# A change to a kernel

A Trainium2 kernel in raw Bass. Each change is traced through the code before it is run; then its result is given, and at the end why.

## The inputs

From the reference program:

~~~python
kernel_name = 'mk_seq_preln_d1_jaxref_r8_38cda3'
_drawn_inputs = setup_inputs
def setup_inputs(seed: int=0):
    np.random.seed(seed)
    _w = jnp.asarray
    def _L0_attn_setup():
        import jax, jax.numpy as jnp
        import numpy as np
        HEADS, D_MODEL, D_V = (16, 128, 64)
        D_K = D_MODEL // HEADS
        key = jax.random.key(seed)
        k1, k2, k3, k4, k5 = jax.random.split(key, 5)
        B, T = (2, 256)
        s = 1.0 / np.sqrt(D_MODEL)
        return {'x': jax.random.normal(k1, (B, T, D_MODEL), dtype=jnp.float32), 'Wq': jax.random.normal(k2, (D_MODEL, HEADS * D_K), dtype=jnp.float32) * s, 'Wk': jax.random.normal(k3, (D_MODEL, HEADS * D_K), dtype=jnp.float32) * s, 'Wv': jax.random.normal(k4, (D_MODEL, HEADS * D_V), dtype=jnp.float32) * s, 'Wo': jax.random.normal(k5, (HEADS * D_V, D_MODEL), dtype=jnp.float32) * (1.0 / np.sqrt(HEADS * D_V))}
    _L0_attn_in = _L0_attn_setup()
    def _L0_ffn_setup():
        import jax, jax.numpy as jnp
        import numpy as np
        NUM_EXPERTS = 8
        EXPERT_CAPACITY = 2.0
        key = jax.random.key(seed)
        k1, k2, k3, k4 = jax.random.split(key, 4)
        B, T, C, H, E = (4, 512, 128, 512, NUM_EXPERTS)
        x = jax.random.normal(k1, (B, T, C), jnp.float32)
        gate_w = jax.random.normal(k2, (C, E), jnp.float32) * 0.02
        w1 = jax.random.normal(k3, (E, C, H), jnp.float32) * 0.02
        w2 = jax.random.normal(k4, (E, H, C), jnp.float32) * 0.02
        return {'x': x, 'gate_w': gate_w, 'w1': w1, 'w2': w2}
    _L0_ffn_in = _L0_ffn_setup()
    _d = {'L0_attn_x': _L0_attn_in['x'], 'L0_attn_Wq': _L0_attn_in['Wq'], 'L0_attn_Wk': _L0_attn_in['Wk'], 'L0_attn_Wv': _L0_attn_in['Wv'], 'L0_attn_Wo': _L0_attn_in['Wo'], 'L0_ffn_gate_w': _L0_ffn_in['gate_w'], 'L0_ffn_w1': _L0_ffn_in['w1'], 'L0_ffn_w2': _L0_ffn_in['w2']}
    _x0 = _d['L0_attn_x']
    _d['L0_attn_x'] = jax.random.normal(jax.random.fold_in(jax.random.key(seed), 1), (16, 256, 128), dtype=_x0.dtype)
    del _x0
    return _d
def setup_inputs(seed=0):
    import zlib
    import numpy as np
    out = dict(_drawn_inputs(seed))
    spreads = {}
    factors = {'L0_ffn_gate_w': 5.358, 'L0_ffn_w1': 4.79, 'L0_ffn_w2': 4.711}
    for name, (base, spread) in spreads.items():
        noise = np.random.default_rng([zlib.crc32(name.encode()), seed]).standard_normal(out[name].shape)
        drawn = base * np.exp(spread * noise) if base else spread * noise
        out[name] = jnp.asarray(drawn.astype(out[name].dtype))
    for name, factor in factors.items():
        out[name] = (out[name] * factor).astype(out[name].dtype)
    return out
~~~

## The kernel

This version passes the check below. Parts that the changes do not touch are left out, as marked.

~~~python
import numpy as np
import concourse.bass as bass
from concourse import mybir
from contextlib import ExitStack
F32 = mybir.dt.float32
F32R = mybir.dt.float32r
BF16 = mybir.dt.bfloat16
U32 = mybir.dt.uint32
ALU = mybir.AluOpType
ACT = mybir.ActivationFunctionType
AX = mybir.AxisListType
P = 128
B, T, D = 16, 256, 128
TB = T // P
H, DK, DV = 16, 8, 64
HG = 4
G = H // HG
ROWS = P // HG
HALF = P // 2
UNITS = B * G
E, FF = 8, 512
CAP = 2 * T // E
# ... lines 23 to 41 left out
OWN = 2
# ... lines 43 to 53 left out
def f32(ap):
    return ap.bitcast(F32)
def block_kernel(nc, x, w_q, w_k, w_v, w_o, gate_w, w1, w2, out):
    x_tiles = x.rearrange("b (t p) d -> p (b t) d", p=P)
    out_tiles = out.rearrange("b (t p) d -> p (b t) d", p=P)
    with ExitStack() as ctx:
# ... lines 60 to 83 left out
        neg_max = sb("neg_max", [P, RING, 2, HG])
        sums = sb("sums", [P, RING, 2, HG])
        inv = sb("inv", [P, RING, 2, HG])
# ... lines 87 to 107 left out
        with ExitStack() as early:
            def sa(name, shape, dt=F32):
                return sb(name, shape, dt, early)
            k_diag_even = sa("k_diag_even", [P, G, HG, T], F32R)
            k_diag = [k_diag_even, sa("k_diag_odd", [P, G, HG, T], F32R)]
            qT = [sa(f"qT{r}", [P, G, T], F32R) for r in range(RING)]
            prob = [sa(f"prob{r}", [P, HG * 3 * P]) for r in range(RING)]
            probn = [sa(f"probn{r}", [P, HG * 3 * P]) for r in range(RING)]
            probT = [sa(f"probT{r}", [P, HG * 3 * P]) for r in range(RING)]
# ... lines 117 to 153 left out
        tok_rows = nc.dram_tensor("tok_rows", [P, CAP], BF16).ap()
        s0_ps = ps("s0_ps", [P, HG, P])
        s1_ps = ps("s1_ps", [P, HG, T])
# ... lines 157 to 171 left out
        own_w_hi, own_w_lo = k_diag[1][:, 0, 0:2, :], k_diag[1][:, 0, 2:4, :]
        own_hi = [k_diag[1][:, 1, 2 * g:2 * g + 2, :] for g in range(OWN)]
# ... lines 174 to 203 left out
        zeroed_own = sem("zeroed_own")
        signs = sem("signs")
        own_w = sem("own_w")
        wv_hi_done = sem("wv_hi_done")
        wv_lo_done = sem("wv_lo_done")
# ... lines 209 to 212 left out
        own_k_done = sem("own_k_done")
        own_ready = sem("own_ready")
        own_keys_ready = sem("own_keys_ready")
# ... lines 216 to 278 left out
        QK_LOADS = 16 * (1 + HG)
        LO, HI = slice(0, HALF), slice(HALF, P)
        Q_HI, Q_LO = (0, q_rows, (0, 1)), (0, q_rows, (2, 3))
        K_HI, K_LO = (1, k_rows, (0, 2)), (1, k_rows, (1, 3))
        def store_rows(engine, b, source, rows):
            w, to, copies = rows
# ... lines 285 to 294 left out
        def at(u, units):
            return isinstance(u, int) and u in units
        block = ctx.enter_context(nc.Block())
        @block.sync
        def _(sp):
            def load_x(i):
                part = slice(XPARTS[i] * TB, XPARTS[i + 1] * TB)
                sp.dma_start(x_all[:, part, :], x_tiles[:, part, :]).then_inc(x_loaded[i], 16)
            def load_rows(b, groups, loaded, heads=range(HG)):
                sp.dma_start(f32(qT[b % RING][:, groups, :]),
                             q_rows[b % RING].rearrange("(j i) r d t -> (i r d) j t", j=G)[:, groups, :]).then_inc(loaded, 16)
                for i in heads:
                    sp.dma_start(f32(k_diag[b % RING][i * ROWS:(i + 1) * ROWS, groups, i, :]),
# ... lines 308 to 315 left out
            for b in range(B):
# ... lines 317 to 325 left out
                if b < RING:
                    sp.wait_ge(zeroed[b], (G - OWN, G)[b])
                await_count(sp, s1_done, G * (b - 1))
                load_rows(b, slice(OWN if b == 0 else 0, G), qk_loaded)
# ... lines 330 to 336 left out
            rows = tok_rows.rearrange("(b e) s -> b (e s)", e=E)
            def store_toks(p):
                part = slice(p * HALF, (p + 1) * HALF)
# ... lines 340 to 342 left out
            def load_toks(i):
                await_count(sp, pick_ready, (i - 1) * LB)
                if i < RING:
                    sp.wait_ge(qk_done, B)
                    sp.wait_ge(xT_done, B)
                    sp.wait_ge(wv_lo_done, 2)
                sp.dma_start(toks[i % RING][:, :, :],
                             bcast(rows[i * LB:(i + 1) * LB, :], 0, P)).then_inc(toks_loaded[i], 16)
# ... lines 351 to 362 left out
                sp.dma_start(out_tiles[:, bass.ds(b * TB, TB), :], x_all[:, bass.ds(b * TB, TB), :]).then_inc(stored, 16)
            sp.wait_ge(stored, 16 * B)
        @block.gpsimd
        def _(pool):
            nc.gpsimd.memset(ident[:, :], 0.0).then_inc(consts, 1)
            nc.gpsimd.memset(ident_bf[:, :], 0.0).then_inc(consts, 1)
            nc.gpsimd.memset(causal[:, :], 0.0).then_inc(consts, 1)
            nc.gpsimd.memset(neg_half[:, :], -0.5)
            nc.gpsimd.memset(eps_sb[:, :], EPS).then_inc(consts, 1)
            pool.wait_ge(consts, 4)
            for m in (ident, ident_bf):
                nc.gpsimd.affine_select(out=m[:, :], in_=m[:, :], compare_op=ALU.not_equal, fill=1.0, base=0,
                                        pattern=[[-1, P]], channel_multiplier=1).then_inc(consts2, 1)
            nc.gpsimd.affine_select(out=causal[:, :], in_=causal[:, :], compare_op=ALU.is_ge, fill=MASKED,
                                    base=0, pattern=[[-1, P]], channel_multiplier=1).then_inc(consts2, 1)
            def mask_shapes():
                nc.gpsimd.memset(causal_halves[:, :, :], 0.0).then_inc(consts, 1)
                nc.gpsimd.memset(low_rows_of[:, :, :], 0.0).then_inc(consts, 1)
                pool.wait_ge(consts, 6)
                pool.wait_ge(consts2, 3)
                nc.gpsimd.affine_select(out=causal_halves[:, :, :], in_=causal_halves[:, :, :], compare_op=ALU.is_ge,
                                        fill=MASKED, base=0, pattern=[[-HALF, 2], [-1, HALF]],
                                        channel_multiplier=1).then_inc(halves, 1)
                for a, base in ((0, -HALF), (1, HALF)):
                    nc.gpsimd.affine_select(out=low_rows_of[:, a, :], in_=low_rows_of[:, a, :], compare_op=ALU.not_equal,
                                            fill=1.0, base=base, pattern=[[-1, P]], channel_multiplier=1).then_inc(halves, 1)
                pool.wait_ge(halves, 3)
            def half_products():
                pool.wait_ge(halves_copied, 2)
                for at in (HALF - 1, P - 1):
                    nc.gpsimd.affine_select(out=half_masks[:, 1, :], in_=half_masks[:, 1, :], compare_op=ALU.not_equal,
                                            fill=MASKED, base=-at, pattern=[[0, HALF]], channel_multiplier=1).then_inc(halves, 1)
                    nc.gpsimd.affine_select(out=half_rows[:, 1, LO], in_=half_rows[:, 1, LO], compare_op=ALU.not_equal,
                                            fill=1.0, base=-at, pattern=[[0, HALF]], channel_multiplier=1).then_inc(halves, 1)
                    nc.gpsimd.affine_select(out=half_rows[:, 1, HI], in_=half_rows[:, 1, HI], compare_op=ALU.not_equal,
                                            fill=0.0, base=-at, pattern=[[0, HALF]], channel_multiplier=1).then_inc(halves, 1)
                    pool.wait_ge(halves, 6 if at < HALF else 9)
            def norm1_scale(b):
                pool.wait_ge(stats1, b + 1)
                nc.gpsimd.tensor_tensor(var1[:, :], mv1[:, :, 1], eps_sb[:, :], ALU.add).then_inc(var1_done, 1)
                pool.wait_ge(var1_done, b + 1)
                nc.gpsimd.tensor_tensor(rstd1[:, :], var1[:, :], neg_half[:, :], ALU.pow).then_inc(rstd1_done, 1)
            def first_scale():
                pool.wait_ge(var1_done, 1)
                nc.gpsimd.tensor_tensor(rstd1[:, :], var1[:, :], neg_half[:, :], ALU.pow).then_inc(rstd1_done, 1)
            def second_norm():
                pool.wait_ge(rstd1_done, 1)
                pool.wait_ge(stats1, 2)
                nc.gpsimd.tensor_tensor(var2[:, :], mv2[:, :, 1], eps_sb[:, :], ALU.add).then_inc(var1_done, 1)
                pool.wait_ge(var1_done, 2)
                nc.gpsimd.tensor_tensor(rstd2[:, :], var2[:, :], neg_half[:, :], ALU.pow).then_inc(rstd1_done, 1)
                pool.wait_ge(rstd1_done, 2)
                pool.wait_ge(xT_done, 1)
                for tb in range(TB):
# ... lines 417 to 422 stand in the diff
                nc.gpsimd.tensor_tensor(wv_lo[:, half], wv_raw[:, half], f32(wv_hi[:, half]), ALU.subtract).then_inc(wv_lo_done, 1)
            def norm_scale(b):
                pool.wait_ge(stats2, b + 1)
                nc.gpsimd.tensor_tensor(var2[:, :], mv2[:, :, 1], eps_sb[:, :], ALU.add).then_inc(var2_done, 1)
                pool.wait_ge(var2_done, b + 1)
                nc.gpsimd.tensor_tensor(rstd2[:, :], var2[:, :], neg_half[:, :], ALU.pow).then_inc(rstd2_done, 1)
            def numbers():
                nc.gpsimd.iota(tok_no[:, :], pattern=[[P, TB]], base=0, channel_multiplier=1,
                               allow_small_or_imprecise_dtypes=True).then_inc(numbered, 1)
                nc.gpsimd.iota(col_no[:, :], pattern=[[1, T]], base=0, channel_multiplier=0,
                               allow_small_or_imprecise_dtypes=True).then_inc(numbered, 1)
            def split_w1(e):
                pool.wait_ge(w1_hi_done, e // 2 + 1)
                nc.gpsimd.tensor_tensor(w1_lo[:, e, :], w1_raw[:, e, :], f32(w1_hi[:, e, :]),
                                        ALU.subtract).then_inc(w1_ready, 1)
            def batch(b, par):
                for j in range(G):
                    u, r = b * G + j, j % RING
                    if j == 1 and has(b + 2, B) and not at(u, (1,)):
                        norm1_scale(b + 2)
                    if j == 0 and has(b - 2, B):
                        norm_scale(b - 2)
                    if has(u, UNITS):
                        pool.wait_ge(inv0, u + 1)
                        await_count(pool, t_done, (u - 1) * 3)
                        nc.gpsimd.tensor_tensor(
                            probn[r][:, 0:HG * P].rearrange("p (i k) -> p i k", i=HG),
                            prob[r][:, 0:HG * P].rearrange("p (i k) -> p i k", i=HG),
                            bcast(inv[:, r, 0, :], 2, P), ALU.mult).then_inc(normed, 1)
                    if has(u, UNITS):
                        pool.wait_ge(inv1, u + 1)
                        nc.gpsimd.tensor_tensor(
                            probn[r][:, HG * P:].rearrange("p (i k) -> p i k", i=HG),
                            prob[r][:, HG * P:].rearrange("p (i k) -> p i k", i=HG),
                            bcast(inv[:, r, 1, :], 2, T), ALU.mult).then_inc(normed, 1)
                    if at(u, (1,)):
                        norm1_scale(2)
                    if at(u, (6,)):
                        numbers()
                    if at(u, SPLIT_UNITS):
                        split_w1(u - SPLIT_UNITS[0])
            mask_shapes()
            first_scale()
            half_products()
# ... lines 467 to 472 stand in the diff
            norm_scale(B - 2)
            for e in range(4, E):
                split_w1(e)
            norm_scale(B - 1)
            for m in range(B):
                parts = y_parts[m // QB % RING]
                pool.wait_ge(y_hi_ready, m + 1)
                nc.gpsimd.tensor_tensor(parts[:, :, m % EP, 1, :], y_sb[m % RING][:, :, :],
                                        f32(parts[:, :, m % EP, 0, :]), ALU.subtract).then_inc(y_lo_ready, 1)
        @block.scalar
        def _(act):
            def zero_keys(r, j, done):
                act.wait_ge(consts, 4)
                nc.scalar.activation(k_diag[r][:, j, :, :].rearrange("p i t -> p (i t)"),
                                     eps_sb[:, 0:1].broadcast_to([P, HG * T]), ACT.Copy, scale=0.0).then_inc(done, 1)
            def split_qk_weights():
                for w in range(2):
                    act.wait_ge(wqk_loaded[w], 16)
                    nc.scalar.activation(wqk_hi[:, w, :], wqk_raw[:, w, :], ACT.Copy,
                                         scale=(DK ** -0.5 if w == 0 else 1.0)).then_inc(w_hi, 1)
            def split_own_keys():
                act.wait_ge(own_done, 2)
                act.wait_ge(signs, 3)
                nc.scalar.activation(own_hi[0][:, 1, :], own_ps[0][1], ACT.Copy, scale=hi_sign[:, 1:2]).then_inc(own_k_hi_done, 1)
            def own_keys():
                act.wait_ge(own_k_done, 1)
                act.wait_ge(zeroed_own, OWN)
                for i in range(2, HG):
                    rows = slice(i * ROWS, (i + 1) * ROWS)
                    last = nc.scalar.activation(k_diag[0][rows, 0, i, :], f32(own_hi[0][rows, 1, :]), ACT.Copy)
                last.then_inc(own_keys_ready, 1)
            def repeat_weights():
                act.wait_ge(w_hi, 2)
                for w in range(2):
                    nc.scalar.activation(own_w_hi[:, w, :].rearrange("p (i r d) -> p i r d", r=4, d=DK),
                                         bcast(f32(wqk_hi[:, w, 0:OWN * HG * DK]).rearrange("p (i d) -> p i d", d=DK), 2, 4),
                                         ACT.Copy).then_inc(own_w, 1)
            def split_norms(b, par, source=misc_ps[0]):
                act.wait_ge(xT_done, b + 1)
                nc.scalar.activation(xT_hi[par][:, :], source[:, 0:T], ACT.Copy).then_inc(xT_hi_done, 1)
            def split_qk(b):
                act.wait_ge(qk_done, b + 1)
                await_count(act, qk_stored, QK_STORES * b)
                nc.scalar.activation(qk_hi[:, :, :], misc_ps[0][:, :].rearrange("p (a t) -> p a t", a=2),
                                     ACT.Copy).then_inc(qk_hi_done, 1)
            def copy_values(w, q, vb, source=misc_ps[0]):
                act.wait_ge(v_done, w + 1)
                await_count(act, ctx_done, w - q - G)
                nc.scalar.activation(v_sb[vb][:, q % 2, (q // 2) * 512:(q // 2 + 1) * 512],
                                     source[:, :], ACT.Copy).then_inc(v_ready, 1)
            def exps(r, block_, scores, keys, first, done):
                for i in range(HG):
                    last = nc.scalar.activation(
                        prob[r][:, first + i * keys:first + (i + 1) * keys], scores[:, i, :], ACT.Exp,
# ... lines 527 to 538 left out
            def split_w1(ep):
                pair = slice(2 * ep, 2 * ep + 2)
# ... lines 541 to 568 left out
            def batch(b, par):
                for j in range(G):
# ... lines 571 to 582 left out
                    if at(u, (63,)):
                        copy_xin(0)
                    if has(u + 1, UNITS):
                        act.wait_ge(max1, u + 2)
                        exps(r1, 1, s1_ps, T, HG * P, exp1)
                    if has(u - 1, UNITS):
                        copy_turned_late(u - 1, rm)
                    if at(u, (63,)):
# ... lines 591 to 595 left out
                    if at(u, (41,)):
                        weights(0)
                    if at(u, W1_UNITS):
                        split_w1(u - W1_UNITS[0])
            act.dma_start(wqk_raw[:, 0, :], w_q).then_inc(wqk_loaded[0], 16)
            zero_keys(0, 0, zeroed_own)
            zero_keys(0, 1, zeroed_own)
            split_qk_weights()
            zero_keys(1, 2, zeroed[1])
            repeat_weights()
            zero_keys(1, 3, zeroed[1])
# ... lines 607 to 611 left out
            own_keys()
# ... lines 613 to 618 left out
            exps(0, 1, s1_ps, T, HG * P, exp1)
# ... lines 620 to 656 left out
                    for b in GATHERED_AFTER.get(n, ()):
                        copy_xin(b)
                elif has(m, B):
                    split_y(m)
        @block.vector
        def _(dve):
            def norm_stats(src, bn, mv, bn_done, bn_count, stats_done):
                nc.vector.memset(holds_wait[:, :], 0.0)
                for tb in range(TB):
                    last = nc.vector.bn_stats(bn[:, tb, :], src(tb))
                last.then_inc(bn_done, 1)
                dve.wait_ge(bn_done, bn_count)
                nc.vector.memset(holds_wait[:, :], 0.0)
                for tb in range(TB):
                    last = nc.vector.bn_aggr(mv[:, tb, :], bn[:, tb, :])
                last.then_inc(stats_done, 1)
            def norm(dst, src, mv, rstd, done):
                for tb in range(TB):
                    last = nc.vector.tensor_scalar(dst[:, tb, :], src(tb), mv[:, tb, 0:1], rstd[:, tb:tb + 1],
                                                   ALU.subtract, ALU.mult)
                last.then_inc(done, 1)
            def split_qk_weights():
                dve.wait_ge(w_hi, 2)
                nc.vector.scalar_tensor_tensor(out=wqk_lo[:, 0, :], in0=wqk_raw[:, 0, :], scalar=DK ** -0.5,
                                               in1=f32(wqk_hi[:, 0, :]), op0=ALU.mult, op1=ALU.subtract).then_inc(w_lo, 1)
                nc.vector.tensor_tensor(wqk_lo[:, 1, :], wqk_raw[:, 1, :], f32(wqk_hi[:, 1, :]),
                                        ALU.subtract).then_inc(w_lo, 1)
            def sign_copies():
                dve.wait_ge(consts2, 1)
                for w, low in enumerate((ident[:, :].rearrange("p (a l c) -> p a l c", a=HG, l=2)[:, :, 1, :],
                                         ident[:, :].rearrange("p (a l c) -> p a l c", a=2 * HG, l=2)[:, :, 1, :])):
                    nc.vector.tensor_reduce(out=is_low[:, w:w + 1], in_=low, axis=AX.XY, op=ALU.add).then_inc(signs, 1)
                dve.wait_ge(signs, 2)
                nc.vector.tensor_scalar(hi_sign[:, :], is_low[:, :], -2.0, 1.0, ALU.mult, ALU.add).then_inc(signs, 1)
            def repeat_weights():
                dve.wait_ge(w_lo, 2)
                for w in range(2):
                    nc.vector.tensor_copy(own_w_lo[:, w, :].rearrange("p (i r d) -> p i r d", r=4, d=DK),
                                          bcast(wqk_lo[:, w, 0:OWN * HG * DK].rearrange("p (i d) -> p i d", d=DK), 2, 4)
                                          ).then_inc(own_w, 1)
            def split_own(g):
                dve.wait_ge(own_done, 2 * g + 1)
                dve.wait_ge(signs, 3)
                nc.vector.tensor_scalar(own_hi[g][:, 0, :], own_ps[g][0], hi_sign[:, 0:1], None, ALU.mult).then_inc(own_q_hi_done, 1)
                if g > 0:
                    dve.wait_ge(own_done, 2 * g + 2)
                    nc.vector.tensor_scalar(own_hi[g][:, 1, :], own_ps[g][1], hi_sign[:, 1:2], None,
                                            ALU.mult).then_inc(own_k_hi_done, 1)
            def own_rows(g):
                dve.wait_ge(own_k_hi_done, g + 1)
                nc.vector.scalar_tensor_tensor(out=own_hi[g][:, 1, :], in0=own_ps[g][1], scalar=is_low[:, 1:2],
                                               in1=f32(own_hi[g][:, 1, :]), op0=ALU.mult, op1=ALU.add).then_inc(own_k_done, 1)
                dve.wait_ge(own_q_hi_done, g + 1)
                nc.vector.scalar_tensor_tensor(out=qT[0][:, g, :], in0=own_ps[g][0], scalar=is_low[:, 0:1],
# ... lines 711 to 717 stand in the diff
            def copy_half_masks():
                for rows, a in ((LO, 0), (HI, 1)):
                    last = nc.vector.tensor_copy(half_masks[rows, :, :], bcast(causal_halves[rows, a, :], 1, 2))
                last.then_inc(halves_copied, 1)
            def copy_half_rows():
                dve.wait_ge(halves, 3)
                dve.wait_ge(consts2, 2)
                nc.vector.tensor_copy(half_rows[LO, 0, :], ident_bf[LO, :])
                nc.vector.tensor_copy(half_rows[HI, 0, :], low_rows_of[HI, 0, :])
                nc.vector.tensor_copy(half_rows[LO, 1, :], low_rows_of[LO, 1, :])
                nc.vector.tensor_copy(half_rows[HI, 1, :], ident_bf[HI, :]).then_inc(halves_copied, 1)
            def first_var():
                dve.wait_ge(stats1, 1)
                nc.vector.tensor_scalar(var1[:, :], mv1[:, :, 1], EPS, None, ALU.add).then_inc(var1_done, 1)
            def zero_keys(r, j):
                dve.wait_ge(consts, 4)
                nc.vector.tensor_scalar(k_diag[r][:, j, :, :].rearrange("p i t -> p (i t)"),
                                        eps_sb[:, 0:1].broadcast_to([P, HG * T]), 0.0, None, ALU.mult).then_inc(zeroed[r], 1)
            def norm1(b):
                dve.wait_ge(rstd1_done, b + 1)
                await_count(dve, xT_done, b)
                norm(xn1, lambda tb: x_all[:, b * TB + tb, :], mv1, rstd1, xn1_ready)
            def split_norms(b, par, source=misc_ps[0]):
                dve.wait_ge(xT_hi_done, b + 1)
                nc.vector.tensor_tensor(xT_lo[par][:, :], source[:, 0:T], f32(xT_hi[par][:, :]),
                                        ALU.subtract).then_inc(xT_ready, 1)
            def split_qk(b):
                dve.wait_ge(qk_hi_done, b + 1)
                nc.vector.tensor_tensor(qk_lo[:, :, :], misc_ps[0][:, :].rearrange("p (a t) -> p a t", a=2),
                                        f32(qk_hi[:, :, :]), ALU.subtract).then_inc(qk_lo_done, 1)
            def add_x(b):
                tiles = bass.ds(b * TB, TB)
                dve.wait_ge(wo_done, (b + 1) * G)
                nc.vector.tensor_tensor(x_all[:, tiles, :], misc_ps[1][:, 0:T].rearrange("p (t d) -> p t d", t=TB),
                                        x_all[:, tiles, :], ALU.add).then_inc(x1_ready, 1)
            def norm2_stats(b):
                dve.wait_ge(x1_ready, b + 1)
                await_count(dve, rstd2_done, b)
                norm_stats(lambda tb: x_all[:, b * TB + tb, :], bn6b, mv2, bn2_done, b + 1, stats2)
            def norm2(b):
                dve.wait_ge(rstd2_done, b + 1)
                await_count(dve, x2T_done, b)
                await_count(dve, xg_lo_done, b)
                norm(xn2, lambda tb: x_all[:, b * TB + tb, :], mv2, rstd2, xn2_ready)
            def copy_gate(b, source):
                dve.wait_ge(gate_done, b + 1)
                nc.vector.tensor_copy(gate_logit[:, bass.ds(b * TB, TB), :],
                                      source[:, 0:TB * E].rearrange("p (t e) -> p t e", t=TB)).then_inc(gate_ready, 1)
            def copy_x2T(b, source):
                dve.wait_ge(x2T_done, b + 1)
                await_count(dve, gate_done, b)
                nc.vector.tensor_copy(xn2T[:, :], source[:, 0:T]).then_inc(x2T_ready, 1)
            def split_xg(b):
                dve.wait_ge(xg_hi_done, b + 1)
# ... lines 772 to 828 left out
            def slots(p):
                dve.wait_ge(twiceT_done[p], 1)
                for to, at_ in ((slot_tok, T), (slot_prob, T + HALF)):
                    by_pair = side_ps[:, at_:at_ + HALF].rearrange("p (b ep h) -> p h ep b", b=PASS, h=2)
                    for half in range(2):
                        rows = slice(half * CAP, (half + 1) * CAP)
                        nc.vector.tensor_copy(to[rows, :, p * PASS:(p + 1) * PASS],
                                              by_pair[rows, half, :, :]).then_inc(slots_ready[p], 1)
# ... lines 837 to 852 left out
                nc.vector.tensor_tensor(xin_lo[b // QB % RING][:, :, b % QB, :], pick_ps[b % RING],
                                        f32(xin_hi[b // QB % RING][:, :, b % QB, :]), ALU.subtract).then_inc(xin_lo_ready, 1)
            def take_gathered(b):
                if b + 1 not in (PASS, PASS + 3, PASS + 4) and b + 1 < B:
                    picks(b + 1)
                split_xin(b)
            def placing(b):
                dve.wait_ge(slots_ready[b // PASS], 4)
                if b == 0:
                    dve.wait_ge(gate_done, B)
                    dve.wait_ge(wo_done, UNITS)
                    dve.wait_ge(s1_done, UNITS)
                    dve.wait_ge(xg_hi_done, B)
                    dve.wait_ge(xg_lo_done, B)
                for ep in range(EP):
                    last = nc.vector.tensor_scalar(place_of(b)[:, ep, :], col_no[:, :],
                                                   slot_tok[:, ep, b:b + 1], None, ALU.is_equal)
                last.then_inc(place_ready, 1)
            def add_out(b):
                tiles = slice(b * TB, (b + 1) * TB)
                dve.wait_ge(out_done, b + 1)
                nc.vector.tensor_tensor(x_all[:, tiles, :], out_ps_of(b)[:, :, 0, :], x_all[:, tiles, :],
                                        ALU.add).then_inc(out_hi_added, 1)
                dve.wait_ge(out_hi_added, b + 1)
                nc.vector.tensor_tensor(x_all[:, tiles, :], out_ps_of(b)[:, :, 1, :], x_all[:, tiles, :],
                                        ALU.add).then_inc(out_ready, 1)
            def scale_y(m):
                dve.wait_ge(slots_ready[m // QB * QB // PASS], 4)
                dve.wait_ge(y_done, m + 1)
                if m == 0:
                    dve.wait_ge(normed, 2 * UNITS)
                await_count(dve, y_lo_ready, m - 1)
                chances = slot_prob[:, m % EP, m // QB * QB:(m // QB + 1) * QB]
                nc.vector.tensor_tensor(y_sb[m % RING][:, :, :], y_ps, bcast(chances, 2, D), ALU.mult).then_inc(y_ready, 1)
            def batch(b, par):
                for j in range(G):
                    u = b * G + j
                    r1, r2, rm = (j + 1) % RING, j % RING, (j + 1) % RING
                    if has(u + 1, UNITS):
                        dve.wait_ge(s1_done, u + 2)
                        nc.vector.tensor_reduce(out=neg_max[:, r1, 1, :], in_=s1_ps[:, :, :], axis=AX.X,
                                                op=ALU.max, negate=True).then_inc(max1, 1)
                    if j == 3 and has(b - 1, B):
                        add_x(b - 1)
                    if has(u + 1, UNITS):
                        dve.wait_ge(exp0, u + 2)
                        nc.vector.reciprocal(inv[:, r1, 0, :], sums[:, r1, 0, :]).then_inc(inv0, 1)
                    if has(u + 2, UNITS) and has(u + 1, UNITS):
                        nc.vector.tensor_copy(s0_ps[:, :, :], bcast(causal[:, :], 1, HG)).then_inc(filled0, 1)
                    if j == 0 and has(b - 3, B):
                        if at(u, (44,)):
                            dve.wait_ge(probsT_done[0], 1)
                        copy_gate(b - 3, misc_ps[0])
                        if at(u, (44,)):
# ... lines 907 to 912 stand in the diff
                                dve.wait_ge(x_loaded[i], 16)
                        norm_stats(lambda tb: x_all[:, (b + 2) * TB + tb, :], bn6, mv1, bn1_done, b + 3, stats1)
                    if j == 1 and has(b + 2, B):
                        norm1(b + 2)
                    if j == 3 and has(b - 1, B):
                        norm2_stats(b - 1)
                    if j == 0 and has(b - 2, B):
                        norm2(b - 2)
                    if j == 1 and has(b - 2, B):
                        copy_x2T(b - 2, misc_ps[0])
                    if j == 2 and has(b + 2, B):
                        split_norms(b + 2, par)
                    if j == 3 and has(b + 2, B):
                        split_qk(b + 2)
                    if j == 2 and has(b - 2, B):
                        split_xg(b - 2)
                    if has(u - 2, UNITS):
                        copy_context(u - 2, r2)
                    if at(u, (63,)):
                        picks(2)
                    if has(u - 1, UNITS):
                        copy_turned(u - 1, rm)
                    if has(u + 2, UNITS):
                        dve.wait_ge(s0_done, u + 3)
                        nc.vector.tensor_reduce(out=neg_max[:, r2, 0, :], in_=s0_ps[:, :, :], axis=AX.X,
                                                op=ALU.max, negate=True).then_inc(max0, 1)
                    if at(u, (0,)):
                        norm_stats(lambda tb: x_all[:, 2 * TB + tb, :], bn6, mv1, bn1_done, 3, stats1)
                    if at(u, (40,)):
                        shift_logits(0)
                    if at(u, (42,)):
                        softmax(0)
                    if at(u, TOP_UNITS):
                        for s in TOP_UNITS[u]:
                            top_round(0, s)
                    if at(u, (60,)):
                        tops(0)
                    if at(u, (61,)):
                        picks(0)
                    if at(u, (62,)):
                        picks(1)
                    if at(u, (63,)):
                        split_xin(0)
                        picks(3)
                        split_xin(1)
# ... lines 958 to 965 stand in the diff
            dve.wait_ge(x_loaded[0], 16)
            norm_stats(lambda tb: x_all[:, tb, :], bn6, mv1, bn1_done, 1, stats1)
            first_var()
            copy_half_rows()
            norm1(0)
            split_qk_weights()
            repeat_weights()
            split_norms(0, 0, t_ps[1])
            copy_half_masks()
            split_own(0)
            own_rows(0)
            split_qk(0)
            dve.wait_ge(x_loaded[1], 16)
            norm_stats(lambda tb: x_all[:, TB + tb, :], bn6b, mv2, bn1_done, 2, stats1)
            dve.wait_ge(s0_done, 1)
            nc.vector.tensor_reduce(out=neg_max[:, 0, 0, :], in_=s0_ps[:, :, :], axis=AX.X, op=ALU.max, negate=True).then_inc(max0, 1)
            dve.wait_ge(s1_done, 1)
            nc.vector.tensor_reduce(out=neg_max[:, 0, 1, :], in_=s1_ps[:, :, :], axis=AX.X, op=ALU.max, negate=True).then_inc(max1, 1)
            split_own(1)
            dve.wait_ge(exp0, 1)
            nc.vector.reciprocal(inv[:, 0, 0, :], sums[:, 0, 0, :]).then_inc(inv0, 1)
            nc.vector.tensor_copy(s0_ps[:, :, :], bcast(causal[:, :], 1, HG)).then_inc(filled0, 1)
            own_rows(1)
            dve.wait_ge(exp1, 1)
            nc.vector.reciprocal(inv[:, 0, 1, :], sums[:, 0, 1, :]).then_inc(inv1, 1)
            split_norms(1, 1, t_ps[1])
            dve.wait_ge(s0_done, 2)
            nc.vector.tensor_reduce(out=neg_max[:, 1, 0, :], in_=s0_ps[:, :, :], axis=AX.X, op=ALU.max, negate=True).then_inc(max0, 1)
            zero_keys(1, 0)
            batches(dve, batch)
            copy_context(62, 0)
            split_xin(2)
            copy_turned(63, 1)
            picks(4)
            split_xin(3)
            copy_context(63, 1)
            picks(5)
            norm2(B - 2)
            dve.wait_ge(twiceT_done[0], 1)
            copy_gate(B - 3, side_ps)
            slots(0)
            split_xg(B - 2)
            copy_x2T(B - 2, side_ps)
            add_x(B - 1)
            norm2_stats(B - 1)
            split_xin(4)
            norm2(B - 1)
            for n in range(B + 2):
                for b in GATHERED_AT.get(n, ()):
                    take_gathered(b)
                if n == 1:
                    copy_gate(B - 2, side_ps)
                    split_xg(B - 1)
                if n == 2:
# ... lines 1020 to 1062 left out
        def _(pe):
# ... lines 1064 to 1068 left out
            def first_own_product():
                part = slice(0, P)
# ... lines 1071 to 1077 left out
            def second_own_product():
                part = slice(P, 2 * P)
# ... lines 1080 to 1092 left out
            def values(q, xb, to=misc_ps[0]):
                toks = slice((q % 2) * P, (q % 2 + 1) * P)
                cols = slice((q // 2) * 512, (q // 2 + 1) * 512)
                split_product(to[:, :], xT_hi[xb][:, toks], xT_lo[xb][:, toks],
                              wv_hi[:, cols], wv_lo[:, cols]).then_inc(v_done, 1)
            def first_scores(q, kb):
                nc.tensor.matmul(s0_ps[:, :, :], qT[kb][:, q, 0:P], k_diag[kb][:, q, :, 0:P], start=False, stop=True,
                                 skip_group_check=True).then_inc(s0_done, 1)
            tiles = ((LO, 0), (HI, 2))
            def mask_second():
                for half in range(2):
                    cols = slice(P + half * HALF, P + (half + 1) * HALF)
                    for rows, i in tiles:
                        nc.tensor.matmul(s1_ps[:, i:i + 2, cols], half_rows[rows, half, :],
                                         bcast(half_masks[rows, half, :], 1, 2),
                                         start=(half == 0), stop=False, skip_group_check=True)
            def second_products(q, kb):
                for rows, i in tiles:
                    last = nc.tensor.matmul(s1_ps[:, i:i + 2, :], qT[kb][rows, q, P:T], k_diag[kb][rows, q, i:i + 2, :],
# ... lines 1112 to 1116 left out
            def turn(w, rm):
                pe.wait_ge(normed, w * 2 + 2)
                q0 = probn[rm][:, 0:HG * P].rearrange("p (i k) -> p i k", i=HG)
                q1 = probn[rm][:, HG * P:].rearrange("p (i k) -> p i k", i=HG)
# ... lines 1121 to 1127 left out
            def turn_last(w, rm):
                pe.wait_ge(t_act, w * 2 + 1)
                q1 = probn[rm][:, HG * P:].rearrange("p (i k) -> p i k", i=HG)
                t = t_ps[rm][:, :].rearrange("p (i q) -> p i q", i=HG)
                for i in range(HG):
                    last = nc.tensor.transpose(t[:, i, :], q1[:, i, P:T], ident[:, :])
                last.then_inc(t_done, 1)
            def contexts(w, g, vb, r):
# ... lines 1136 to 1140 left out
                for pair in range(2):
                    for kb in range(TB):
                        for half in range(2):
                            i = 2 * pair + half
                            h = g * HG + i
                            rhs = (pt[:, i * T:(i + 1) * T] if kb == 0 else
                                   pt[:, HG * T + i * P:HG * T + (i + 1) * P])
# ... lines 1148 to 1188 left out
            def hidden(n, k):
# ... lines 1190 to 1199 left out
                for c in range(2):
                    at_ = slice((2 * (k % 2) + c) * P, (2 * (k % 2) + c + 1) * P)
# ... lines 1202 to 1231 left out
            def batch(b, par):
                for j in range(G):
# ... lines 1234 to 1249 left out
                    if j == 0 and has(b - 3, B):
# ... lines 1251 to 1253 left out
                        if at(u, (44,)):
# ... lines 1255 to 1264 left out
                        pe.wait_ge(ctx_ready, w + 1)
                        if g == 0:
                            await_count(pe, x1_ready, b)
                        if isinstance(u, int) and w == 0:
                            pe.wait_ge(wo_loaded, 32)
                        project(w, g, rm)
                    if has(u - 1, UNITS):
                        turn_last(u - 1, rm)
                    if at(u, (62,)):
                        gather(0)
                    if at(u, (63,)):
                        gather(1)
                    if has(u + 2, UNITS):
                        if at(u, (0,)):
                            pe.wait_ge(qk_loaded, QK_LOADS)
                        if j == 2:
                            pe.wait_ge(qk_loaded, QK_LOADS * (b + 2))
                        await_count(pe, filled0, u + 2)
                        first_scores((j + 2) % G, par if j < 2 else 1 - par)
                    if has(u + 2, UNITS):
                        w, q = u + 2, (j + 2) % G
                        xb = par if j < 2 else 1 - par
                        await_count(pe, v_ready, w)
                        if at(u, (0,)):
                            pe.wait_ge(wv_lo_done, 2)
                            pe.wait_ge(qk_lo_done, 2)
                        if at(u, (44,)):
                            pe.wait_ge(rounds[0], 1)
                        if j == 0:
                            await_count(pe, gate_ready, b - 2 if has(b - 3, B) else 0)
                        if j == 1:
                            await_count(pe, x2T_ready, b - 1 if has(b - 2, B) else 0)
                        if j == 2 and has(b + 2, B):
                            pe.wait_ge(xT_ready, b + 3)
                        if j == 3 and has(b + 2, B):
                            pe.wait_ge(qk_lo_done, b + 3)
                        values(q, xb)
            turn_first_norms(0, t_ps[1])
            nc.tensor.matmul(s0_ps[:, :, :], ident_bf[:, :], bcast(causal[:, :], 1, HG), start=True, stop=True)
            pe.wait_ge(xT_hi_done, 1)
            first_own_product()
            pe.wait_ge(w_hi, 2)
            pe.wait_ge(w_lo, 2)
            queries_keys(0)
            second_own_product()
            pe.wait_ge(halves, 9)
            mask_second()
            pe.wait_ge(own_ready, 1)
            pe.wait_ge(own_keys_ready, 1)
            first_scores(0, 0)
            second_products(0, 0)
            pe.wait_ge(wv_hi_done, 1)
            pe.wait_ge(wv_lo_done, 1)
            values(0, 0, misc_ps[1])
# ... lines 1319 to 1324 stand in the diff
            pe.wait_ge(qk_lo_done, 1)
            queries_keys(1)
            batches(pe, batch)
            turn(63, 1)
            gather(2)
            contexts(62, 2, 1, 0)
            pe.wait_ge(ctx_ready, 62)
            project(61, 1, 1)
            turn_last(63, 1)
            gather(3)
            contexts(63, 3, 1, 1)
            hidden(0, 0)
            hidden(0, 1)
            pe.wait_ge(ctx_ready, 63)
            project(62, 2, 0)
            pe.wait_ge(x2T_ready, B - 2)
            pe.wait_ge(t_act, 2 * UNITS)
            gate(B - 3, side_ps)
            turn_tops(0)
            hidden(0, 2)
            pe.wait_ge(ctx_ready, 64)
            project(63, 3, 1)
            hidden(0, 3)
            pe.wait_ge(gate_ready, B - 2)
            pe.wait_ge(slots_ready[0], 4)
            pe.wait_ge(xn2_ready, B - 1)
            turn_norms(B - 2, side_ps)
            gather(4)
            for n in range(1, B + 2):
                for b in GATHERED_AT.get(n, ()):
                    gather(b)
                if has(n, B):
                    hidden(n, 0)
                    hidden(n, 1)
                    if n == 1:
                        pe.wait_ge(x2T_ready, B - 1)
                        gate(B - 2, side_ps)
                for b in GATHERED_AMID.get(n, ()):
                    gather(b)
                if n == 2:
                    pe.wait_ge(x2T_ready, B)
                    gate(B - 1, side_ps)
                if has(n - 1, B):
                    expert_out(n - 1)
                if has(n, B):
                    hidden(n, 2)
                    hidden(n, 3)
                for b in GATHERED_AFTER.get(n, ()):
                    gather(b)
                if n == 6:
                    turn_tops(1)
                if n == 3:
                    pe.wait_ge(gate_ready, B)
                    turn_probs(1, side_ps[0:HALF, 0:T])
# ... lines 1379 to 1418 left out
~~~

## The check

Each version is built for the chip and then run in the instruction-level simulator with its race detector on. The run must end, and the outputs must be finite and agree with the reference within bounds. A version can fail by a data race, a semaphore race, a deadlock, NaN or inf, wrong values, a read of memory that it has not written, or a refusal by the build. The simulator fills memory that was never written with NaN and refuses most reads of bytes that still belong to an earlier tile. The race detector takes semaphore waits and drains, with what follows from them, as order. Queue order serves between TensorE's matmuls and transposes, except in the row-tile case below; on another engine it does not order a compute instruction's write after an earlier compute instruction's read, whatever the distance. It also counts as data races, when nothing orders them, two engines on one PSUM bank and 32-partition quadrant, reads included; two matmuls from different row tiles of one tiling mode into one bank and quadrant; and two Pool instructions in which different Q7 cores both read or both write the same 16 partitions, the cores being counted from each operand's start partition. A wait on an engine's compute instruction covers its earlier compute instructions. Most reads of SBUF or PSUM bytes last written under another tensor's name are refused, padding included.

## Change 1, to the kernel above

~~~diff
--- before.py
+++ after.py
@@ -417,6 +417,14 @@
                     last = nc.gpsimd.tensor_scalar(xn1[:, tb, :], x_all[:, TB + tb, :], mv2[:, tb, 0:1], rstd2[:, tb:tb + 1],
                                                    ALU.subtract, ALU.mult)
                 last.then_inc(xn1_ready, 1)
+            def own_keys():
+                pool.wait_ge(own_k_done, 2)
+                pool.wait_ge(zeroed_own, OWN)
+                pool.wait_ge(wv_lo_done, 2)
+                for i in range(2, HG):
+                    rows = slice(i * ROWS, (i + 1) * ROWS)
+                    nc.gpsimd.tensor_copy(k_diag[0][rows, 1, i, :], f32(own_hi[1][rows, 1, :])).then_inc(own_keys_ready, 1)
+                    pool.wait_ge(own_keys_ready, i)
             def split_values_weights(k):
                 half = slice(k * 512, (k + 1) * 512)
                 pool.wait_ge(wv_hi_done, 1)
@@ -467,6 +475,7 @@
             split_values_weights(0)
             second_norm()
             split_values_weights(1)
+            own_keys()
             batches(pool, batch)
             for e in range(len(SPLIT_UNITS), 4):
                 split_w1(e)
@@ -711,7 +720,7 @@
                                                in1=f32(own_hi[g][:, 0, :]), op0=ALU.mult, op1=ALU.add)
                 dve.wait_ge(own_k_done, g + 1)
                 dve.wait_ge(zeroed_own, OWN)
-                for i in range(2 if g == 0 else HG):
+                for i in range(2):
                     rows = slice(i * ROWS, (i + 1) * ROWS)
                     last = nc.vector.tensor_copy(k_diag[0][rows, g, i, :], f32(own_hi[g][rows, 1, :]))
                 last.then_inc(own_ready, 1)
@@ -907,6 +916,8 @@
                             copy_probs(0, misc_ps[0][0:HALF, T:2 * T])
                     if at(u, (0,)):
                         split_qk(1)
+                    if at(u, (1,)):
+                        zero_keys(1, 1)
                     if j == 0 and has(b + 2, B) and not at(u, (0,)):
                         if isinstance(b, int) and b == 2:
                             for i in range(2, len(XPARTS) - 1):
@@ -958,8 +969,6 @@
                     if has(u + 1, UNITS):
                         dve.wait_ge(exp1, u + 2)
                         nc.vector.reciprocal(inv[:, r1, 1, :], sums[:, r1, 1, :]).then_inc(inv1, 1)
-                    if at(u, (0,)):
-                        zero_keys(1, 1)
             zero_keys(0, 2)
             sign_copies()
             zero_keys(0, 3)
@@ -1319,6 +1328,7 @@
             values(1, 0, t_ps[0])
             turn_first_norms(1, t_ps[1])
             pe.wait_ge(own_ready, 2)
+            pe.wait_ge(own_keys_ready, 3)
             pe.wait_ge(filled0, 1)
             first_scores(1, 0)
             pe.wait_ge(xT_ready, 2)
~~~

### Trace

1. The diff, hunk by hunk.
- Pool gains `own_keys()`: waits on `own_k_done` 2, `zeroed_own` 2 and `wv_lo_done` 2, then two copies from `own_hi[1]` (`k_diag[1][:, 1, 3, :]`) into `k_diag[0][rows, 1, i, :]` for i = 2, 3, each adding 1 to `own_keys_ready`.
- Pool calls it after `split_values_weights(1)`, before `batches`.
- DVE `own_rows(1)` copies blocks i = 0, 1 only; g = 0 is unchanged.
- DVE runs `zero_keys(1, 1)` at u = 1.
- The `zero_keys(1, 1)` at the end of u = 0 goes.
- PE adds `pe.wait_ge(own_keys_ready, 3)` before `first_scores(1, 0)`.

2. Is every block of group 1 in `k_diag[0]` still written? Each block has ROWS = 32. DVE writes i = 0 on partitions 0-31 and i = 1 on 32-63. Pool writes i = 2 on 64-95 and i = 3 on 96-127. The set is the former four blocks. The zeros beneath come from ACT's `zero_keys(0, 1, zeroed_own)`, and both writers wait on `zeroed_own` at OWN = 2. Writers do not overlap in partitions, and no write can precede the zeros.

3. Does Pool read finished data? The source is written first by DVE `split_own(1)`, then rewritten over all 128 partitions by the `scalar_tensor_tensor` in `own_rows(1)` that increments `own_k_done`. Only `own_rows(0)` and `own_rows(1)` make that increment in the printed code, so `pool.wait_ge(own_k_done, 2)` means the second rewrite is complete. Source partitions equal destination partitions, so values land in the right heads.

4. Operand legality: both operands are in SBUF, never PSUM. They start at partition 64 or 96 with 32 partitions and 256 contiguous 4-byte elements. The output is float32r, read as fp32 on the input side, as in the DVE copy it replaces; the source was written under the float32r name by DVE, so its precision is already that of the output. Pool accepts `tensor_copy`.

5. Pool cores. Counted from the operand's start, core 0 handles partitions 64-79 for i = 2, where a full-width Pool instruction has core 4. The last earlier Pool instruction is `split_values_weights(1)`, whose increment brings `wv_lo_done` to 2. `pool.wait_ge(wv_lo_done, 2)` therefore covers it and all earlier Pool work. Between the copies, the wait with i = 2 demands `own_keys_ready` ≥ 2. After the second, i = 3 demands 3. So the full-width `tensor_tensor` at u = 0 of the batch starts after both copies are complete. The GPSIMD page of the Trainium skill says consecutive Pool instructions are no barrier between cores; here a completion wait stands at each joint.

6. Semaphore arithmetic on `own_keys_ready`. ACT adds 1 (`last.then_inc(own_keys_ready, 1)`), Pool adds 1 twice, total 3. Can PE's earlier wait for 1 be met by Pool's increment rather than ACT's? Pool's first copy needs `own_k_done` 2, from `own_rows(1)`. DVE reaches that only after `dve.wait_ge(s0_done, 1)`, and `first_scores(0, 0)` is issued after `pe.wait_ge(own_keys_ready, 1)`. Pool's increments thus follow that PE wait, which only ACT can satisfy. Pool's wait for 2 needs ACT's increment plus its own first, and the second is not issued yet. Pool's wait for 3 and PE's wait for 3 need all three. Each value has one set of increments.

7. Could the longer chain close a cycle? PE now waits on Pool, Pool on `own_rows(1)`. DVE before that point needs `s0_done` 1, `s1_done` 1, `own_done` 4 and `exp0` 1. PE makes the first three before the new wait: `second_own_product()`, `first_scores(0, 0)` and `second_products(0, 0)` stand earlier. Those need `halves` 9 and `wv_lo_done` 1, and Pool issues them before `own_keys()`. ACT's exp needs `max0` 1, which DVE issues after `s0_done` 1. `values(1, 0, t_ps[0])` and `turn_first_norms(1, t_ps[1])` need Pool's split and second norm, also earlier; the middle of ACT's prologue (lines 613-618) is left out, but Pool's added waits name nothing from after `own_rows(1)`. Pool's first batch wait, `inv0` 1, is made by DVE before `own_rows(1)`. There is no loop back.

8. PE's reads. `first_scores(1, 0)` reads `k_diag[0][:, 1, :, 0:P]`, and the later second products for q = 1 read its blocks 0 and 1 on the `LO` rows and its blocks 2 and 3 on the `HI` rows. PE has `own_ready` 2 for DVE's half and `own_keys_ready` 3 for Pool's. The next overwrite of those blocks is SP's load for b = 2, behind `s1_done` 4, which follows PE's reads and so Pool's writes.

9. Now the hazard of the relocated zeroing: `zero_keys(1, 1)` overwrites `k_diag[1][:, 1]`, which holds the bytes Pool reads. What orders Pool's read before DVE's write? At u = 1 DVE first passes `dve.wait_ge(s1_done, 3)`; even the earlier `dve.wait_ge(s0_done, 2)` would do, because the matmul making it is issued after `pe.wait_ge(own_keys_ready, 3)`. Pool's final copy is complete by then. DVE's own reads of `own_hi` are carried by `own_ready` 2 into the same matmul, and ACT's read of `own_hi[0]` by `own_keys_ready` 1. DVE queue order need not serve for the write after read.

10. Does later zeroing starve the load? SP for b = 1 waits for `zeroed[1]` at 4: two from ACT (groups 2, 3), one from `zero_keys(1, 0)`, one from `zero_keys(1, 1)`. The count stays 4. PE first needs b = 1 rows at j = 2 of b = 0, `qk_loaded` at `QK_LOADS * 2`, i.e. u = 2. DVE's u = 1 zeroing waits on `s1_done` 3, made by scores for unit 2; DVE's own schedule requires that unit's scores during u = 1, while `max1` for unit 2 is needed by ACT at u = 1. Lines 1234-1249, where PE issues them, are left out. The wait existed before in that position, but zeroing now hangs behind it. Unit 2's second products use batch 0 keys, and `if has(u + 1, UNITS)` on DVE pairs them with u = 1, before PE's j = 2 load wait at the end of u = 2. The printed lines show no cycle.

11. Neighbours of the moved instruction. At u = 0 the reciprocal into `inv` now directly precedes u = 1's wait; they share no bytes. At u = 1, zeroing sits ahead of `norm1(2)`, which has its own `rstd1_done` 3 wait. Pool's `norm1_scale(2)` needs `stats1` 3, issued at u = 0, independent of the zeroing. `zero_keys` reads only `eps_sb`, behind `consts` 4.

12. Weighing: no fault emerges. The riskiest new access is Pool's read of `own_hi[1]` against DVE's zeroing of the same bytes; `pe.wait_ge(own_keys_ready, 3)` followed by DVE's score waits closes it. Left-out PE and ACT lines leave a small doubt. The forecast is a pass.

Verdict before the run: it passes the check (chance of passing: 90 in 100).

### Result

The version passed the check.

## Why change 1 passed

A near version failed with a data race:

~~~text
RaceCondition: Serialization hazard (Pool instruction with Q7 core 4 reading SBUF partitions 64-79 then Pool instruction with Q7 core 0 reading SBUF partitions 64-79): the earlier instruction is Pool instruction #31 and engine Pool is only synchronized with Pool instructions through #28 when the current instruction issues; two Q7 cores both reading, or both writing, the same 16 SBUF partitions at the same time can corrupt data and hang the Pool engine (seen on trn2 hardware). Make the Pool engine wait for the earlier instruction's completion before it issues the current one.
Earlier instruction:
[cut]
~~~

From that version to this one:

~~~diff
--- before.py
+++ after.py
@@ -421,8 +421,9 @@
                 pool.wait_ge(own_k_done, 2)
                 pool.wait_ge(zeroed_own, OWN)
+                pool.wait_ge(wv_lo_done, 2)
                 for i in range(2, HG):
                     rows = slice(i * ROWS, (i + 1) * ROWS)
                     nc.gpsimd.tensor_copy(k_diag[0][rows, 1, i, :], f32(own_hi[1][rows, 1, :])).then_inc(own_keys_ready, 1)
-                pool.wait_ge(own_keys_ready, 3)
+                    pool.wait_ge(own_keys_ready, i)
             def split_values_weights(k):
                 half = slice(k * 512, (k + 1) * 512)
~~~

The easiest place to break is Pool's entry into `own_keys()`. Just before it, `split_values_weights(1)` issues a `tensor_tensor` over all 128 partitions, in which core 4 handles partitions 64-79. The first new copy starts at partition 64, so there core 0 handles 64-79. The rule, stated by the check and the message and settled as real on trn2, forbids two Q7 cores both reading or both writing the same 16 partitions in unordered Pool instructions.

`pool.wait_ge(wv_lo_done, 2)` closes this: the second increment comes from that `tensor_tensor`, and a wait on a compute instruction covers its engine's earlier compute instructions. The near version lacked the line. Its message names core 4 then core 0, both reading 64-79, with Pool synchronized only through #28 while the earlier instruction is #31. Instruction #31 is likely that `tensor_tensor`. `own_k_done` and `zeroed_own` are raised by other engines and did not order it.

The other differing line moves the wait inside the loop. The two copies use disjoint partitions, 64-95 and 96-127, so this rule does not need a wait between them. After them, reaching `own_keys_ready` 3 keeps the next full-width Pool instruction behind both, in either version.

The moved `zero_keys(1, 1)` is safe because DVE has passed `s0_done` 2, which follows PE's wait for `own_keys_ready` 3.

The trace in hindsight. Step 5 decided it: core 0 against core 4 on partitions 64-79, closed by `wv_lo_done` 2; the near run confirms that danger. Step 7 is false in "Those need `halves` 9 and `wv_lo_done` 1": `first_scores(0, 0)` and `second_products(0, 0)` stand before `pe.wait_ge(wv_lo_done, 1)`, so the first score products do not need it; only `values(0, 0, misc_ps[1])` onward does. Its conclusion is unaffected, since Pool raises it before `own_keys()`. Steps 7 and 10 rested partly on left-out ACT and PE lines; the pass settles their deadlock doubts for the simulator. Steps 6 and 9 recount correctly: three increments in all, and DVE waits of `s0_done` 2 and `s1_done` 3.

To carry over. When Pool gains an instruction on operands starting at a nonzero partition, count the Q7 cores from that start, and look for a wait on Pool's own preceding full-width instruction as well as on the producers; check the same again towards the next full-width Pool instruction.
